# A change to a kernel

A Trainium2 kernel in raw Bass. Each change is traced through the code before it is run; then its result is given, and at the end why.

## The inputs

From the reference program:

~~~python
kernel_name = 'mk_gnn_ffn_d2_gnn_r8_1fa3ff'
~~~

The reference program's inputs, by name, type and shape:

~~~text
x: float32 [3750, 512]
src: int32 [60000]
dst: int32 [60000]
edge_type_8: int32 [60000]
edge_weight: float32 [60000]
L0_gnn_Wfc: float32 [8, 64, 512]
L0_gnn_Wa: float32 [8, 128]
L0_gnn_w1: float32 [256, 512]
L0_gnn_b1: float32 [256]
L0_gnn_w2: float32 [512, 256]
L0_gnn_b2: float32 [512]
L0_gnn_ln_g: float32 [512]
L0_gnn_ln_b: float32 [512]
L0_ffn_gate_weight: float32 [512, 16]
L0_ffn_w1: float32 [16, 512, 512]
L0_ffn_b1: float32 [16, 512]
L0_ffn_w2: float32 [16, 512, 512]
L0_ffn_b2: float32 [16, 512]
L1_gnn_W: float32 [512, 512]
L1_gnn_a_src: float32 [8, 64]
L1_gnn_a_dst: float32 [8, 64]
L1_gnn_et_emb: float32 [8, 8]
L1_gnn_ln_gamma: float32 [512]
L1_gnn_ln_beta: float32 [512]
L1_ffn_Wr: float32 [8, 512]
L1_ffn_br: float32 [8]
L1_ffn_W1: float32 [8, 512, 256]
L1_ffn_b1: float32 [8, 256]
L1_ffn_W2: float32 [8, 256, 512]
L1_ffn_b2: float32 [8, 512]
~~~

## The kernel

This version passes the check below. Parts that the changes do not touch are left out, as marked.

~~~python
from contextlib import ExitStack
import concourse.bass as bass
from concourse import mybir
F32 = mybir.dt.float32
BF16 = mybir.dt.bfloat16
I32 = mybir.dt.int32
ALU = mybir.AluOpType
ACT = mybir.ActivationFunctionType
AX = mybir.AxisListType.X
P = 128
N = 3750
D = 512
# ... lines 13 to 15 left out
H, DH = 8, 64
E = 60000
CH = 16
GE = 256
J = GE // P
# ... lines 21 to 23 left out
NG = EPAD // GE
NGR = -(-E // GE)
SB = 2 * GE
TBLK = 4
HT = NT // 2
STEPS = NGR + NT - 1
RING = 6
MS = 3
# ... lines 32 to 52 left out
assert NT % TB == 0 and MT % TB == 0 and NT % CB == 0 and STEPS % RING == 0 and PQ * Q0 == CAP and NG >= NGR and P * CH * GC * J == EPAD
# ... lines 54 to 68 left out
def wait_here(eng, sem, value, passed):
    eng.wait_ge(sem, value)
    eng.sem_inc(passed, 1)
def bcast_last(ap, n):
    return ap.unsqueeze(len(ap.shape)).to_broadcast([*ap.shape, n])
class Core:
    pass
def setup(k, I):
    nc = k.nc
    with ExitStack() as ctx:
# ... lines 79 to 84 left out
        dst_i = sb("dst_i", [P, NG * J], I32)
        lo_i = sb("lo_i", [P, NG * J], I32)
        lo = sb("lo", [P, NG * J], BF16)
        hi = sb("hi", [P, NG * J], BF16)
# ... lines 89 to 100 left out
        kk = sb("kk", [P, STEPS], F32)
# ... lines 102 to 105 left out
        steps_i = sb("steps_i", [P, 2, STEPS], I32)
        kg = sb("kg", [P, NT - 1], F32)
        group_at = sb("group_at", [P, NGR], F32)
        freed = sb("freed", [P, NGR], F32)
        ck = sb("ck", [P, STEPS], F32)
        q7 = sb("q7", [P, P], F32)
        spread_at = sb("spread_at", [P, HT * H + P], F32)
        src_i = sb("src_i", [P, NG * J], I32)
        part_i = sb("part_i", [P, 2, NG * J], I32)
        part = sb("part", [P, 2, NG * J], BF16)
# ... lines 116 to 118 left out
        NOH = NG * J // TO
        with nc.Block() as block:
# ... lines 121 to 134 left out
            def _(pool):
# ... lines 136 to 147 left out
                g.iota(k.iota[:, :], pattern=[[1, P]], base=0, channel_multiplier=0, allow_small_or_imprecise_dtypes=True)
                g.iota(k.tile_iota[:, :], pattern=[[1, NT]], base=0, channel_multiplier=0, allow_small_or_imprecise_dtypes=True)
                g.iota(dump[:, :], pattern=[[P, NT]], base=EPAD, channel_multiplier=1, allow_small_or_imprecise_dtypes=True)
                g.iota(gate_i[:, :], pattern=[[0, 1]], base=0, channel_multiplier=1)
                g.iota(kk[:, :], pattern=[[1, STEPS]], base=0, channel_multiplier=0, allow_small_or_imprecise_dtypes=True)
                g.iota(g256[:, :], pattern=[[GE, NGR - 1]], base=GE, channel_multiplier=0, allow_small_or_imprecise_dtypes=True)
                g.iota(group_at[:, :], pattern=[[1, NGR]], base=0, channel_multiplier=0, allow_small_or_imprecise_dtypes=True)
                g.iota(spread_at[:, :], pattern=[[1, HT * H + P]], base=-HT * H, channel_multiplier=0, allow_small_or_imprecise_dtypes=True)
                g.iota(q7[:, :], pattern=[[0, CH], [1, H]], base=0, channel_multiplier=0, allow_small_or_imprecise_dtypes=True)
                g.iota(k.node[:, :], pattern=[[P, NT]], base=0, channel_multiplier=1, allow_small_or_imprecise_dtypes=True)
                chain(g.iota(shifts[:, :], pattern=[[-1, 30]], base=29, channel_multiplier=0))
        with nc.Block() as block:
            @block.sync
            def _(sp):
                sp.wait_ge(parts_ready, 1)
                sp.dma_start(k.src_lo.rearrange("(p n) -> p n", p=P), part[:, 0, :]).then_inc(parts_stored, 16)
                sp.dma_start(k.src_hi.rearrange("(p n) -> p n", p=P), part[:, 1, :]).then_inc(parts_stored, 16)
                sp.wait_ge(parts_stored, 32)
            @block.vector
            def _(dve):
                v = nc.vector
                chain = Chain(dve, chain_sem)
                v.tensor_single_scalar(part_i[:, 0, :], src_i[:, :], P - 1, ALU.bitwise_and)
                chain(v.tensor_single_scalar(part_i[:, 1, :], src_i[:, :], 7, ALU.logical_shift_right))
                v.tensor_copy(part[:, :, :], part_i[:, :, :]).then_inc(parts_ready, 1)
                v.tensor_copy(k.iota_bf[:, :], k.iota[:, :])
                v.tensor_copy(k.pid[:, :], gate_i[:, :])
                v.tensor_tensor(k.bits[:, :], one_i[:, :], shifts[:, :], ALU.logical_shift_left)
                v.tensor_scalar(k.valid[:, :], k.node[:, :], float(N), None, ALU.is_lt)
                v.tensor_copy(k.dst_groups[:, :], dst_i[:, :])
                v.memset(ones_row[:, :], 1.0)
                v.memset(k.eps[:, :], EPS)
                v.tensor_single_scalar(pmod_i[:, 0:1], gate_i[:, :], H - 1, ALU.bitwise_and)
                v.tensor_single_scalar(pmod_i[:, 1:2], gate_i[:, :], 3, ALU.logical_shift_right)
                chain(v.tensor_single_scalar(lo_i[:, :], dst_i[:, :], P - 1, ALU.bitwise_and))
                v.tensor_copy(lo[:, :], lo_i[:, :])
                chain(v.tensor_copy(pmod[:, :], pmod_i[:, :]))
                v.tensor_scalar(k.spread[:, :], spread_at[:, :], pmod[:, 0:1], None, ALU.is_equal)
                v.tensor_copy(k.half_tile[:, 0:1], pmod[:, 1:2])
                v.tensor_scalar(k.half_tile[:, 1:2], pmod[:, 1:2], float(HT), None, ALU.add)
                v.tensor_scalar(k.head_sel[:, :], k.iota[:, 0:H], pmod[:, 0:1], None, ALU.is_equal)
                v.tensor_scalar(k.head_sel_t[:, :], q7[0:H, :], k.pid[0:H, 0:1], None, ALU.is_equal)
                v.tensor_scalar(k.chunk_sel[:, 1:CH + 1], k.iota[:, 0:CH], pmod[:, 1:2], None, ALU.is_equal)
                chain(v.tensor_single_scalar(lo_i[:, :], dst_i[:, :], 7, ALU.logical_shift_right))
                chain(v.tensor_copy(hi[:, :], lo_i[:, :]))
                for b in range(NOH):
                    if b >= 2:
                        dve.wait_ge(onehots_used, b - 1)
                    w = slice(b * TO, b * TO + TO)
                    v.tensor_tensor(oh_lo[:, b % 2], bcast_last(lo[:, w], P), k.iota_bf[:, :].unsqueeze(1).to_broadcast([P, TO, P]), ALU.is_equal)
                    v.tensor_tensor(oh_hi[:, b % 2], bcast_last(hi[:, w], NT), k.iota_bf[:, 0:NT].unsqueeze(1).to_broadcast([P, TO, NT]),
                                    ALU.is_equal).then_inc(onehots_ready, 1)
                dve.wait_ge(onehots_used, NOH)
                v.tensor_copy(hist[:, :], k.ps[0][:, 0:NT]).then_inc(dve_done, 1)
                dve.wait_ge(dve_done, 1)
                v.tensor_scalar(empty[:, :], hist[:, :], 0.0, None, ALU.is_equal)
                dve.wait_ge(pe_done, 1)
                chain(v.tensor_tensor_scan(incl[:, :], ones_row[:, :], k.ps[2][:, 0:NT], 0.0, ALU.mult, ALU.add))
                chain(v.tensor_tensor(first[:, :], incl[:, :], k.ps[2][:, 0:NT], ALU.subtract))
                chain(v.tensor_tensor(first[:, :], first[:, :], k.ps[1][:, 0:NT], ALU.add))
                chain(v.tensor_tensor(dump[:, :], dump[:, :], first[:, :], ALU.subtract))
                chain(v.tensor_tensor(dump[:, :], dump[:, :], empty[:, :], ALU.mult))
                chain(v.tensor_tensor(first[:, :], dump[:, :], first[:, :], ALU.add))
                v.tensor_copy(k.first_edge[:, :], first[:, :])
                for t in range(NT - 1):
                    chain(v.tensor_scalar(cmp[:, :], g256[:, :], incl[:, t:t + 1], 0.0, ALU.is_lt, ALU.add, accum_out=kt[:, t:t + 1]))
                v.tensor_scalar(freed[:, :], group_at[:, :], 1.0, None, ALU.add)
                v.tensor_copy(kg[0:1, :], kt[0:1, :])
                chain(v.memset(ck[:, :], 0.0))
                chain(v.tensor_tensor(kt[:, :], kt[:, :], k.tile_iota[:, 0:NT - 1], ALU.add))
                for t in range(NT - 1):
                    v.scalar_tensor_tensor(freed[0:1, :], group_at[0:1, :], kg[0:1, t:t + 1], freed[0:1, :], ALU.is_ge, ALU.add)
                    chain(v.scalar_tensor_tensor(ck[:, :], kk[:, :], kt[:, t:t + 1], ck[:, :], ALU.is_gt, ALU.add))
                v.tensor_copy(steps_i[:, 1, :], ck[:, :])
                v.tensor_scalar(k.neg_base[:, :], ck[:, :], -float(P), None, ALU.mult)
                v.memset(k.zero_bf[:, :], 0.0)
                chain(v.tensor_tensor(kk[:, :], kk[:, :], ck[:, :], ALU.subtract))
                chain(v.tensor_copy(steps_i[:, 0, :], kk[:, :]))
                v.memset(k.step_tile[:, 0:LATE], 0)
                v.tensor_copy(k.group_freed[:, :], freed[0:1, :])
                v.tensor_copy(k.step_group[:, :], steps_i[0:1, 0, :])
                chain(v.tensor_copy(k.step_tile[:, LATE:], steps_i[0:1, 1, :]))
            @block.tensor
            def _(pe):
                for b in range(NOH):
                    pe.wait_ge(onehots_ready, b + 1)
                    for t in range(TO):
                        mm = nc.tensor.matmul(k.ps[0][:, 0:NT], oh_lo[:, b % 2, t, :], oh_hi[:, b % 2, t, :],
                                              start=(b == 0 and t == 0), stop=(b == NOH - 1 and t == TO - 1))
                    mm.then_inc(onehots_used, 1)
                pe.wait_ge(dve_done, 1)
                nc.tensor.matmul(k.ps[1][:, 0:NT], k.before[:, :], hist[:, :], start=True, stop=True)
                nc.tensor.matmul(k.ps[2][:, 0:NT], k.ones[:, :], hist[:, :], start=True, stop=True).then_inc(pe_done, 1)
def layer_stats(k, name):
    nc = k.nc
    with ExitStack() as ctx:
        sem = lambda n: nc.alloc_semaphore(name=name + n)
        chain_sem, var_ready, std_ready = sem("chain"), sem("var_ready"), sem("std_ready")
        bn = ctx.enter_context(nc.sbuf_tensor(name + "bn", [P, NT, 6], F32))
        std = ctx.enter_context(nc.sbuf_tensor(name + "std", [P, NT], F32))
        with nc.Block() as block:
            @block.vector
            def _(dve):
                chain = Chain(dve, chain_sem)
                for t in range(NT):
                    ins = nc.vector.bn_stats(bn[:, t, :], k.x[:, t, :])
                chain(ins)
                for t in range(NT):
                    ins = nc.vector.bn_aggr(k.mv[:, t, :], bn[:, t, :])
                ins.then_inc(var_ready, 1)
                dve.wait_ge(std_ready, 1)
                nc.vector.reciprocal(k.rstd[:, :], std[:, :])
            @block.scalar
            def _(act):
                act.wait_ge(var_ready, 1)
                nc.scalar.activation(std[:, :], k.mv[:, :, 1], ACT.Sqrt, bias=k.eps[:, 0:1]).then_inc(std_ready, 1)
def normalise(k, out, t):
    return k.nc.vector.tensor_scalar(out, k.x[:, t, :], k.mv[:, t, 0:1], k.rstd[:, bass.ds(t, 1)], ALU.subtract, ALU.mult)
def project(k, name, w_dram, a_src_dram, a_dst_dram):
    nc = k.nc
    with ExitStack() as ctx:
        sem = lambda n: nc.alloc_semaphore(name=name + n)
        sb = lambda n, s, d: ctx.enter_context(nc.sbuf_tensor(name + n, s, d))
        w = sb("w", [P, KC, D], F32)
        a_b = sb("a_b", [P, 2, D], F32)
        hn = sb("hn", [P, 2, D], F32)
        hn_t = sb("hn_t", [P, 2, KC, P], F32)
        z = sb("z", [P, 2, D], F32)
        za = sb("za", [P, 2, 2, D], F32)
        loaded, chain_sem, hn_ready, hn_turned, hn_t_ready, z_ready, z_copied, z_scored, z_stored, z_free, s_stored = (
            sem("loaded"), sem("chain"), sem("hn_ready"), sem("hn_turned"), sem("hn_t_ready"), sem("z_ready"),
            sem("z_copied"), sem("z_scored"), sem("z_stored"), sem("z_free"), sem("s_stored"))
        with nc.Block() as block:
            @block.sync
            def _(sp):
# ... lines 283 to 285 left out
                sp.sem_inc(z_free, 2)
                with sp.Fori(0, NT // 2) as i:
                    for u in range(2):
# ... lines 289 to 291 left out
                        sp.sem_inc(z_free, 1)
# ... lines 293 to 296 left out
            def _(dve):
# ... lines 298 to 300 left out
                dve.sem_inc(z_scored, 2)
# ... lines 302 to 319 left out
            def _(act):
                def turn(n, u):
                    act.wait_ge(hn_turned, n + 1)
                    nc.scalar.copy(hn_t[:, u, :, :].rearrange("p c n -> p (c n)"), k.ps[u][:, :]).then_inc(hn_t_ready, 1)
                def body(i, last):
                    for u in range(2):
# ... lines 326 to 330 left out
                        nc.scalar.copy(z[:, u, :], k.ps[2 + u][:, :]).then_inc(z_copied, 1)
# ... lines 332 to 355 left out
def edge_softmax(k, name, layer, I):
    nc = k.nc
    slope = 0.01 if layer == 0 else 0.2
    with ExitStack() as ctx:
# ... lines 360 to 366 left out
        run_max = k.alpha
# ... lines 368 to 371 left out
        onehot = sb("onehot", [P, 2, SB], F32)
        masked = sb("masked", [P, 2, 2, SB], F32)
        g_s = sb("g_s", [P, J, CH, H], F32)
        g_d = sb("g_d", [P, J, CH, H], F32)
        idx = sb("idx", [P, J, CH], I32)
# ... lines 377 to 385 left out
        idx_ready, gathered, g_turned, g_copied = [sem(f"idx_ready{j}") for j in range(J)], [sem(f"gathered{j}") for j in range(J)], sem("g_turned"), sem("g_copied")
# ... lines 387 to 392 left out
        ev = e[:, :].rearrange("q (g j p) -> q g j p", g=GC, j=J)
# ... lines 394 to 400 left out
        with nc.Block() as block:
            @block.sync
            def _(sp):
# ... lines 404 to 410 left out
                sp.sem_inc(mask_done, NR)
# ... lines 412 to 423 left out
            def _(pool):
# ... lines 425 to 427 left out
                with pool.Fori(0, GC - G0) as g:
                    for j in range(J):
# ... lines 430 to 434 left out
            def _(dve):
                v = nc.vector
                chain = Chain(dve, chain_sem)
                with dve.Fori(0, TBLK) as b:
                    for c in range(CH + 1):
                        if c < CH:
                            dve.wait_ge(rows_loaded[c % NR], b * (32 * CH // NR) + 32 * (c // NR + 1))
                            v.tensor_scalar(onehot[:, c % 2, :], lo_row[:, c % NR, :], k.pid[:, 0:1], None, ALU.is_equal).then_inc(onehot_ready, 1)
                        if c >= 1:
                            u = (c - 1) % 2
                            dve.wait_ge(selected, b * CH + c)
                            for half in range(2):
                                ins = v.scalar_tensor_tensor(masked[0:HT * H, u, half, :], hi_row[0:HT * H, (c - 1) % NR, :],
                                                             k.half_tile[0:HT * H, half:half + 1], k.ps[4 + 2 * u + half][0:HT * H, :],
                                                             ALU.is_equal, ALU.mult)
                            ins.then_inc(mask_done, 1)
                dve.wait_ge(meta, 16 * n_meta)
                v.tensor_tensor(same_prev[:, :], same_prev[:, :].bitcast(I32), t[:, :].bitcast(I32), ALU.is_equal)
                chain(v.tensor_tensor(same_next[:, :], same_next[:, :].bitcast(I32), t[:, :].bitcast(I32), ALU.is_equal))
                v.tensor_reduce(pen[:, 0:1], same_prev[:, :], AX, ALU.min)
                chain(v.tensor_reduce(pen[:, 1:2], same_next[:, :], AX, ALU.min))
                if layer == 1:
# ... lines 457 to 459 left out
                    for kind in range(8):
                        chain(v.tensor_scalar(t[:, :], kinds, float(kind), et[:, kind:kind + 1], ALU.is_equal, ALU.mult))
                        chain(v.tensor_tensor(mod[:, :], mod[:, :], t[:, :], ALU.add))
            @block.tensor
            def _(pe):
                pe.sem_inc(g_copied, 1)
                pe.sem_inc(d_copied, 1)
                pe.sem_inc(block_copied, 1)
                table = k.s_src[:, :, :].rearrange("p (a t) h -> p a (t h)", a=2)
                def body(b, gathers, dsts, last):
                    for c in range(CH + 1):
                        if c < CH:
                            pe.wait_ge(onehot_ready, b * CH + (c + 1))
                            for half in range(2):
                                mm = nc.tensor.matmul(k.ps[4 + 2 * (c % 2) + half][0:HT * H, :], table[:, half, :], onehot[:, c % 2, :], start=True, stop=True)
# ... lines 475 to 481 left out
                            if c % 4 == 3 and c // 4 < dsts:
# ... lines 483 to 485 left out
                                for j in range(J):
# ... lines 487 to 499 left out
            def _(act):
                first = k.first_scores[0:EPAD].rearrange("(c g j p) h -> g j p c h", c=CH, g=GC, j=J)
                def load_dst(g):
                    for j in range(J):
                        act.dma_start(g_d[:, j, :, :], first[g, j]).then_inc(d_loaded, 16)
                def copy_idx(m, j):
                    nc.scalar.copy(idx[:, j, :], k.src_chunks[:, bass.ds((m + G0 * J) * CH, CH)]).then_inc(idx_ready[j], 1)
# ... lines 507 to 510 left out
                def body(b, gathers, dsts, last):
                    for r in range(4):
                        if r < gathers:
                            act.wait_ge(g_turned, b * 4 + (r + 1))
                            nc.scalar.copy(ev[:, G0 + b * 2 + r // 2, r % 2, :], k.ps[0][:, 0:P]).then_inc(g_copied, 1)
                            if not last:
                                copy_idx(b * 4 + (r + 2), r % 2)
                        if r < dsts:
                            act.wait_ge(d_turned, b * 4 + (r + 1))
                            nc.scalar.copy(dv[:, b * 4 + r, :], k.ps[1][:, 0:2 * P]).then_inc(d_copied, 1)
# ... lines 521 to 523 left out
                    nc.scalar.copy(e[:, bass.ds(b * SB, SB)], k.ps[2][:, :]).then_inc(block_copied, 1)
# ... lines 525 to 557 left out
                    dve.wait_ge(from_pe, turns[0])
                    chain(v.tensor_tensor(back[:, :], k.ps[0][:, 0:CH], k.chunk_sel[:, 1:CH + 1], ALU.mult))
                    chain(v.tensor_reduce(init[:, :], back[:, :], AX, ALU.add))
                    chain(v.tensor_tensor_scan(o, s_, x_, init[:, 0:1], op0, op1))
                if layer == 1:
                    dve.wait_ge(loaded, 16 * CH)
                    chain(v.tensor_tensor(mod[:, :], mod[:, :], t[:, :], ALU.mult))
                scan(t, same_prev, d, False, False)
                chain(v.tensor_tensor(e[:, :], e[:, :], t[:, :], ALU.add))
                chain(v.scalar_tensor_tensor(e[:, :], e[:, :], slope, e[:, :], ALU.mult, ALU.max))
                if layer == 1:
                    chain(v.tensor_tensor(e[:, :], e[:, :], mod[:, :], ALU.mult))
                chain(v.tensor_scalar(d[:, :], same_prev[:, :], 1.0, BIG, ALU.subtract, ALU.mult))
                scan(t, d, e, False, True)
                chain(v.tensor_scalar(d[:, :], same_next[:, :], 1.0, BIG, ALU.subtract, ALU.mult))
                chain(v.tensor_copy(run_max[:, :], t[:, :]))
                scan(t, d, run_max, True, True)
                if layer == 1:
                    chain(v.tensor_scalar(t[:, :], t[:, :], 0.0, None, ALU.max))
                v.tensor_tensor(e[:, :], e[:, :], t[:, :], ALU.subtract).then_inc(to_act, 1)
            @block.scalar
            def _(act):
                act.wait_ge(to_act, 1)
                nc.scalar.activation(e[:, :], e[:, :], ACT.Exp).then_inc(from_act, 1)
            @block.tensor
            def _(pe):
                for n in range(3):
                    pe.wait_ge(to_pe, 2 * n + 1)
                    nc.tensor.matmul(k.ps[0][0:H, 0:2 * CH], k.head_sel[:, :], cc[:, :, :].rearrange("p a c -> p (a c)"),
                                     start=True, stop=True).then_inc(from_pe, 1)
                    pe.wait_ge(to_pe, 2 * n + 2)
                    nc.tensor.matmul(k.ps[0][:, 0:CH], k.head_sel_t[:, :], rows[:, 0, :], start=True, stop=True).then_inc(from_pe, 1)
        av = k.alpha[:, :].rearrange("p (c g j h) -> p c g j h", c=CH, g=GC, j=J)
        TURNS = GC * J
        TR = 6
        with nc.Block() as block:
            @block.tensor
            def _(pe):
                for n in range(TURNS):
                    if n >= TR:
                        pe.wait_ge(back_out, n - TR + 1)
                    nc.tensor.transpose(k.ps[n % TR][:, 0:P], e[:, n * P:(n + 1) * P], k.ident[:, :]).then_inc(back_pe, 1)
            @block.scalar
            def _(act):
                ag = av.rearrange("p c g j h -> p (g j) c h")
                with act.Fori(0, TURNS // TR) as i:
                    for u in range(TR):
                        act.wait_ge(back_pe, i * TR + (u + 1))
                        nc.scalar.copy(ag[:, i * TR + u, :, :], k.ps[u][:, 0:P].rearrange("p (c h) -> p c h", c=CH)).then_inc(back_out, 1)
def aggregate(k, name, layer):
    nc = k.nc
    with ExitStack() as ctx:
        sem = lambda n: nc.alloc_semaphore(name=name + n)
        sb = lambda n, s, d: ctx.enter_context(nc.sbuf_tensor(name + n, s, d))
        rel = sb("rel", [P, RING, J], F32)
        alp = sb("alp", [P, RING, J * H], F32)
        zg = sb("zg", [P, SLOTS, J, D], F32)
        msg = sb("msg", [P, MS, J, D], F32)
        onehot = sb("onehot", [P, MS, J, P], F32)
        prepared, msg_ready, summed, evicted, cleared, chain_sem = (
            sem("prepared"), sem("msg_ready"), sem("summed"), sem("evicted"), sem("cleared"), sem("chain"))
        group_ready, slot_free = sem("group_ready"), sem("slot_free")
        gathered = [sem(f"gathered{r}") for r in range(SLOTS)]
# ... lines 621 to 626 stand in the diff
            def _(act):
                def evict(n):
                    act.wait_ge(evicted, n + 1)
                    t = act.value_load(k.step_tile[0:1, bass.ds(n, 1)], min_val=0, max_val=NT - 1)
                    nc.scalar.copy(k.acc_all[:, bass.ds(t, 1), :].rearrange("p a d -> p (a d)"),
                                   flat[:, bass.ds(((t + (NBK - 1)) & (NBK - 1)) * 512, 512)]).then_inc(evicted, 1)
                act.sem_inc(evicted, 1)
                act.wait_ge(cleared, 1)
                with act.Fori(0, ROUNDS) as i:
                    for r in range(RING):
                        g = act.value_load(k.step_group[0:1, bass.ds(i * RING + r, 1)], min_val=0, max_val=NGR - 1)
# ... lines 638 to 644 stand in the diff
                    act.wait_ge(summed, STEPS + r + 2)
                    evict(STEPS + r)
                act.wait_ge(summed, STEPS + RING)
                nc.scalar.copy(k.acc_all[:, NT, :], k.ps[(NT - 1) % NBK]).then_inc(evicted, 1)
                act.wait_ge(evicted, STEPS + LATE + 2)
            @block.gpsimd
            def _(pool):
                for g in range(NGR):
                    r = g % SLOTS
                    if g >= SLOTS:
                        pool.wait_ge(slot_free, g - SLOTS + 1)
                    for j in range(J):
                        n = g * J + j
                        pool.indirect_dma_start(zg[:, r, j, :], None, k.z_rows[:, :],
                                                bass.IndirectOffsetOnAxis(k.src_groups[:, n:n + 1], 0)).then_inc(gathered[r], 16)
            @block.sync
            def _(sp):
                def free(n):
                    steps = sp.value_load(k.group_freed[0:1, n:n + 1], min_val=1, max_val=STEPS)
                    sp.wait_ge(msg_ready, steps)
                    sp.sem_inc(slot_free, 1)
                for g in range(NGR):
                    sp.wait_ge(gathered[g % SLOTS], (g // SLOTS + 1) * (16 * J))
                    sp.sem_inc(group_ready, 1)
                    if AHEAD <= g < AHEAD + NGR - SLOTS:
                        free(g - AHEAD)
            @block.vector
# ... lines 672 to 678 stand in the diff
                        g = dve.value_load(k.step_group[0:1, bass.ds(i * RING + r, 1)], min_val=0, max_val=NGR - 1)
# ... lines 680 to 690 stand in the diff
                    chain(v.tensor_scalar(k.den_inv[:, :], k.ps[NBK][:, 0:NT * H], 1e-30, None, ALU.max))
                else:
                    chain(v.tensor_scalar(k.den_inv[:, :], k.ps[NBK][:, 0:NT * H], 1e-10, None, ALU.add))
                chain(v.reciprocal(k.den_inv[:, :], k.den_inv[:, :]))
            @block.tensor
            def _(pe):
                def open_bank(at):
                    nc.tensor.matmul(flat[:, at], k.zero_bf[:, :], k.zero_bf[:, 0:2], start=True, stop=True, skip_group_check=True)
                pe.wait_ge(cleared, 1)
                pe.sem_inc(summed, RING)
                open_bank(slice(0, 2))
                open_bank(slice(den, den + 2))
                with pe.Fori(0, ROUNDS) as i:
                    for r in range(RING):
                        m = r % MS
                        t = pe.value_load(k.step_tile[0:1, bass.ds(i * RING + (r + LATE), 1)], min_val=0, max_val=NT - 1)
                        pe.wait_ge(evicted, i * RING + (r + LATE))
                        open_bank(bass.ds(((t + 1) & (NBK - 1)) * 512, 2))
                        pe.wait_ge(msg_ready, i * RING + (r + 1))
                        for j in range(J):
                            nc.tensor.matmul(flat[:, bass.ds((t & (NBK - 1)) * 512, 512)], onehot[:, m, j, :], msg[:, m, j, :],
                                             start=False, stop=True, skip_group_check=True)
                            mm = nc.tensor.matmul(flat[:, bass.ds(t * H + den, H)], onehot[:, m, j, :], alp[:, r, j * H:(j + 1) * H],
                                                  start=False, stop=True, skip_group_check=True)
                        mm.then_inc(summed, 1)
class Batches:
    def __init__(self, eng, body, chain=None, per=0):
        with eng.Fori(0, NB // 2 - 1) as i:
            if chain is not None:
                chain.enter(i, 2 * per)
            body(i * 2, 0, False)
            body(i * 2 + 1, 1, False)
        if chain is not None:
            chain.leave(NB // 2 - 1)
        body(NB - 2, 0, False)
        body(NB - 1, 1, True)
def batch_std(k, act, mv, std, var_ready, std_ready, n):
    act.wait_ge(var_ready, n + 1)
    k.nc.scalar.activation(std, mv, ACT.Sqrt, bias=k.eps[:, 0:1]).then_inc(std_ready, 1)
def norm_batch(k, dve, chain, passed, r, stat, mv, var_ready):
    v = k.nc.vector
    for j in range(TB):
        ins = v.bn_stats(stat[:, j, :], r[:, j, :])
    chain(ins)
    dve.sem_inc(passed, 1)
    for j in range(TB):
        ins = v.bn_aggr(mv[:, j, :], stat[:, j, :])
    ins.then_inc(var_ready, 1)
def scale_batch(k, dve, chain, r, mv, std, std_ready, scaled, n):
    v = k.nc.vector
    dve.wait_ge(std_ready, n + 1)
    chain(v.reciprocal(std, std))
    for j in range(TB):
        ins = v.tensor_scalar(r[:, j, :], r[:, j, :], mv[:, j, 0:1], std[:, j:j + 1], ALU.subtract, ALU.mult)
    ins.then_inc(scaled, 1)
def add_batch(k, pool, chain, r, gain, offset, scaled, n):
    g = k.nc.gpsimd
    rows = lambda a: a.unsqueeze(1).to_broadcast([P, TB, D])
    pool.wait_ge(scaled, n + 1)
    chain(g.tensor_tensor(r, r, rows(gain), ALU.mult))
    chain(g.tensor_tensor(r, r, rows(offset), ALU.add))
    return g.tensor_tensor(k.x[:, bass.ds(n * TB, TB), :], k.x[:, bass.ds(n * TB, TB), :], r, ALU.add)
def finish_layer0(k, I):
    nc = k.nc
    name = "fin0_"
    with ExitStack() as ctx:
        sem = lambda n: nc.alloc_semaphore(name=name + n)
        sb = lambda n, s, d: ctx.enter_context(nc.sbuf_tensor(name + n, s, d))
        F = DFF0 // P
        passed = sem("passed")
        w1 = sb("w1", [P, KC, DFF0], F32)
        w2 = sb("w2", [P, F, D], F32)
        b1 = sb("b1", [P, F], F32)
        rowp = sb("rowp", [P, 3, D], F32)
        y = sb("y", [P, TB, D], F32)
        hn = sb("hn", [P, TB, D], F32)
        ex = sb("ex", [P, TB, D], F32)
        res = sb("res", [P, 2, TB, D], F32)
        y_t = sb("y_t", [P, KC, BT], F32)
        h_t = k.alpha[:, 0:F * BT].rearrange("p (f n) -> p f n", f=F)
        stat = sb("stat", [P, 2, TB, 6], F32)
        mv = sb("mv", [P, 2, TB, 2], F32)
        std = sb("std", [P, 2, TB], F32)
        loaded, chain_sem, pool_chain, min_ready, exp_ready, y_ready, y_turned, y_t_ready, h_ready, h_done, o_ready, var_ready, std_ready, scaled, x_added, sums_read = (
            sem(n) for n in ("loaded", "chain", "pool_chain", "min_ready", "exp_ready", "y_ready", "y_turned", "y_t_ready", "h_ready",
                             "h_done", "o_ready", "var_ready", "std_ready", "scaled", "x_added", "sums_read"))
        with nc.Block() as block:
# ... lines 778 to 791 left out
            def _(dve):
                v = nc.vector
                chain = Chain(dve, chain_sem)
                def lower(n):
                    a = k.acc[:, bass.ds(n * TB, TB), :].rearrange("p t (h d) -> p (t h) d", h=H)
                    chain(v.tensor_tensor(a, a, bcast_last(k.den_inv[:, bass.ds(n * (TB * H), TB * H)], DH), ALU.mult))
                    v.tensor_scalar(ex[:, :, :], k.acc[:, bass.ds(n * TB, TB), :], 0.0, None, ALU.min).then_inc(min_ready, 1)
# ... lines 799 to 815 left out
                def body(n, s, last):
# ... lines 817 to 822 left out
                    dve.sem_inc(sums_read, 1)
# ... lines 824 to 826 left out
                dve.sem_inc(y_turned, TB)
                dve.sem_inc(sums_read, 1)
                dve.sem_inc(x_added, 2)
# ... lines 830 to 833 left out
            def _(act):
# ... lines 835 to 838 left out
                def turn(n):
                    for j in range(TB):
                        act.wait_ge(y_turned, n * TB + (j + 1 + TB))
                        nc.scalar.copy(y_t[:, :, j * P:(j + 1) * P], k.ps[j][:, :].rearrange("p (c n) -> p c n", c=KC)).then_inc(y_t_ready, 1)
# ... lines 843 to 879 left out
def finish_layer1(k, I):
    nc = k.nc
    name = "fin1_"
    with ExitStack() as ctx:
# ... lines 884 to 893 left out
        with nc.Block() as block:
# ... lines 895 to 899 left out
            def _(dve):
                v = nc.vector
                chain = Chain(dve, chain_sem)
                def front(n, s):
# ... lines 904 to 906 left out
                    a = k.acc[:, bass.ds(n * TB, TB), :].rearrange("p t (h d) -> p (t h) d", h=H)
                    chain(v.tensor_tensor(a, a, bcast_last(k.den_inv[:, bass.ds(n * (TB * H), TB * H)], DH), ALU.mult))
                    chain(v.tensor_tensor(res[:, s], res[:, s], k.acc[:, bass.ds(n * TB, TB), :], ALU.add))
# ... lines 910 to 914 left out
                dve.sem_inc(x_added, 2)
# ... lines 916 to 927 left out
def router_logits(k, name, w_dram, n_out, logits, x_rows=False, zero_rows=None):
    nc = k.nc
    with ExitStack() as ctx:
# ... lines 931 to 939 left out
        with nc.Block() as block:
            @block.sync
            def _(sp):
# ... lines 943 to 951 left out
                if x_rows:
                    sp.dma_start(k.x_rows.rearrange("(t p) d -> p t d", p=P), k.x[:, :, :]).then_inc(x_done, 16)
                    rows = k.hn_rows.rearrange("(i j p) d -> i p j d", j=TB, p=P)
                    with sp.Fori(0, NB) as i:
# ... lines 956 to 958 left out
                        sp.sem_inc(hn_stored, 1)
# ... lines 960 to 967 left out
            def _(dve):
                dve.sem_inc(hn_stored, 1)
                dve.sem_inc(hn_t_ready, TB)
# ... lines 971 to 977 left out
            def _(act):
                with act.Fori(0, NB) as i:
                    for j in range(TB):
                        act.wait_ge(turned, i * TB + (j + 1))
                        nc.scalar.copy(hn_t[:, j, :], k.ps[j][:, :]).then_inc(hn_t_ready, 1)
                    for j in range(TB):
                        act.wait_ge(scored, i * TB + (j + 1))
                        nc.scalar.copy(logits[:, i * TB + j, :], k.ps[3 + j][:, 0:n_out]).then_inc(logits_copied, 1)
            @block.tensor
            def _(pe):
                pe.wait_ge(loaded, 16)
                pe.sem_inc(logits_copied, TB)
# ... lines 990 to 1001 left out
def choose_tokens(k, I):
    nc = k.nc
    name = "choose_"
    with ExitStack() as ctx:
# ... lines 1006 to 1032 left out
        with nc.Block() as block:
            @block.vector
            def _(dve):
# ... lines 1036 to 1039 left out
                v.tensor_tensor(logits[:, :, :], logits[:, :, :], bcast_last(red[:, :], E0), ALU.subtract).then_inc(to_act, 1)
# ... lines 1041 to 1047 left out
                chain(v.tensor_tensor(by_expert, logits[:, :, :], bcast_last(red[:, :], E0), ALU.mult))
                chain(v.tensor_tensor(by_expert, by_expert, bcast_last(k.valid[:, :], E0), ALU.mult))
                chain(v.tensor_tensor(by_expert, by_expert, bcast_last(vm1[:, :], E0), ALU.add))
                per = 6
                with dve.Fori(0, 30) as b:
                    chain.enter(b, per)
                    bit = k.bits[:, bass.ds(b, 1)].to_broadcast([P, E0])
                    chain(v.tensor_tensor(cand[:, :], thr[:, :], bit, ALU.bitwise_or))
                    chain(v.tensor_tensor(at_least[:, :, :], aff[:, :, :], bcast_last(cand[:, :].bitcast(F32), NT), ALU.is_ge))
                    chain(v.tensor_reduce(count[:, :], at_least[:, :, :], AX, ALU.add))
                    dve.sem_inc(to_pe, 1)
# ... lines 1059 to 1063 left out
                level = bcast_last(thr[:, :].bitcast(F32), NT)
                v.tensor_tensor(sel[:, 0, :, :], aff[:, :, :], level, ALU.is_gt)
                chain(v.tensor_tensor(sel[:, 1, :, :], aff[:, :, :], level, ALU.is_equal))
                dve.sem_inc(to_pe, 1)
# ... lines 1068 to 1078 left out
                chain(v.tensor_tensor(incl[:, 1], incl[:, 1], bcast_last(count[:, :], NT), ALU.add))
# ... lines 1080 to 1094 left out
                v.tensor_tensor(in_quarter[:, :, :, :].rearrange("p e t q -> p (e t) q"), bcast_last(flat(tmp_q), Q0),
                                k.iota[:, 0:Q0].unsqueeze(1).to_broadcast([P, W, Q0]), ALU.is_equal)
                chain(v.scalar_tensor_tensor(place[:, :, :], tmp_q, -float(PQ), pos[:, :, :], ALU.mult, ALU.add))
                v.tensor_tensor(by_quarter[:, :, :, :, :].rearrange("p e t q f -> p (e t) q f"),
                                bcast_last(in_quarter[:, :, :, :].rearrange("p e t q -> p (e t) q"), 5),
# ... lines 1100 to 1115 left out
        with nc.Block() as block:
            @block.vector
            def _(dve):
                v = nc.vector
                dve.sem_inc(list_summed, 2)
                with dve.Fori(0, E0 // 2) as i:
                    for u in range(2):
                        dve.wait_ge(list_summed, i * 2 + (u + 1))
                        at = place[:, :, :].rearrange("p e t -> p (e t)")[:, bass.ds((i * 2 + u) * NT, NT)]
                        v.tensor_tensor(placed[:, u], bcast_last(at, PQ), k.iota_bf[:, 0:PQ].unsqueeze(1).to_broadcast([P, NT, PQ]),
                                        ALU.is_equal).then_inc(placed_ready, 1)
            @block.tensor
            def _(pe):
                pe.sem_inc(list_copied, 2)
                with pe.Fori(0, E0 // 2) as i:
                    for u in range(2):
                        pe.wait_ge(placed_ready, i * 2 + (u + 1))
                        pe.wait_ge(list_copied, i * 2 + (u + 1))
                        for t in range(NT):
                            mm = nc.tensor.matmul(k.ps[u][0:PQ, 0:Q0 * 5], placed[:, u, t, :],
                                                  by_quarter[:, bass.ds(i * 2 + u, 1), t, :, :].rearrange("p a q f -> p (a q f)"),
# ... lines 1137 to 1139 left out
            def _(act):
                with act.Fori(0, E0 // 2) as i:
                    for u in range(2):
                        act.wait_ge(list_summed, i * 2 + (u + 3))
                        nc.scalar.copy(listed[:, bass.ds(i * 2 + u, 1), :, :].rearrange("p a q f -> p (a q f)"),
# ... lines 1145 to 1155 left out
def experts0(k, I):
# ... lines 1157 to 1160 left out
    with ExitStack() as ctx:
# ... lines 1162 to 1181 left out
        b1_col = lambda e, f: b1[:, :, :].rearrange("p e f -> p (e f)")[:, bass.ds(e * F + f, 1)]
        gate_col = lambda e, q: k.slot_gate[:, :, :].rearrange("p e q -> p (e q)")[:, bass.ds(e * Q0 + q, 1)]
# ... lines 1184 to 1188 left out
        with nc.Block() as block:
# ... lines 1190 to 1201 left out
            def _(pool):
# ... lines 1203 to 1207 left out
                def body(i, last):
                    for u in range(U):
# ... lines 1210 to 1217 left out
                        pool.sem_inc(added_all, 1)
# ... lines 1219 to 1222 left out
            def _(dve):
# ... lines 1224 to 1227 left out
                dve.sem_inc(added_all, U)
                dve.sem_inc(y_done, U * Q0)
                def body(i, last):
                    for u in range(U):
                        e = i * U + u
                        dve.wait_ge(added_all, i * U + (u + 1))
                        v.tensor_copy(add_tok[:, u, :], tokens[:, bass.ds(e * Q0, Q0)]).then_inc(add_tok_ready, 1)
                        dve.wait_ge(w_loaded[u], i * 48 + 48)
                        for q in range(Q0):
                            dve.wait_ge(y_ready, i * (U * Q0) + (u * Q0 + q + 1 + U * Q0))
                            if q == 0 and not last:
                                v.tensor_copy(gather_tok[:, u, :], tokens[:, bass.ds(e * Q0 + U * Q0, Q0)]).then_inc(gather_tok_ready, 1)
# ... lines 1240 to 1247 left out
            def _(act):
                def take(n):
                    for q in range(Q0):
                        act.wait_ge(turned, n * Q0 + (q + 1))
                        nc.scalar.copy(xg_t[:, :, q * PQ:(q + 1) * PQ],
# ... lines 1253 to 1264 left out
            def _(pe):
# ... lines 1266 to 1289 left out
                pe.sem_inc(y_ready, U * Q0)
# ... lines 1291 to 1297 left out
def route1(k, I):
    nc = k.nc
    name = "route1_"
    with ExitStack() as ctx:
# ... lines 1302 to 1310 left out
        both = sb("both", [P, E1, NT], F32)
# ... lines 1312 to 1331 left out
        with nc.Block() as block:
# ... lines 1333 to 1336 left out
            def _(pool):
                g = nc.gpsimd
                g.iota(tile_at[:, :], pattern=[[P, MT]], base=0, channel_multiplier=0, allow_small_or_imprecise_dtypes=True)
                g.iota(dump[:, :], pattern=[[P, 2]], base=MT * P, channel_multiplier=1, allow_small_or_imprecise_dtypes=True).then_inc(consts, 1)
            @block.vector
            def _(dve):
# ... lines 1343 to 1350 left out
                v.tensor_tensor(lg[:, :, :], lg[:, :, :], bcast_last(red[:, :], E1), ALU.subtract).then_inc(to_act, 1)
# ... lines 1352 to 1354 left out
                chain(v.tensor_tensor(lg[:, :, :], lg[:, :, :], bcast_last(red[:, :], E1), ALU.mult))
# ... lines 1356 to 1366 left out
                v.tensor_tensor(k.weights[:, :, :], top[:, :, 0:2], bcast_last(red[:, :], 2), ALU.mult)
                expert = k.iota[:, 0:E1].unsqueeze(1).to_broadcast([P, NT, E1])
                for s in range(2):
                    ins = v.tensor_tensor(oh[:, s, :, :], expert, bcast_last(top_f[:, s, :], E1), ALU.is_equal)
                chain(ins)
                for s in range(2):
                    ins = v.tensor_tensor(oh[:, s, :, :], oh[:, s, :, :], bcast_last(k.valid[:, :], E1), ALU.mult)
# ... lines 1374 to 1388 left out
                chain(v.tensor_tensor(slot_e[:, :, :].rearrange("p t e -> p e t"), incl[:, :, :], bcast_last(n_f[:, :], NT), ALU.add))
# ... lines 1390 to 1412 left out
        with nc.Block() as block:
            @block.vector
            def _(dve):
                v = nc.vector
                dve.sem_inc(slot_free, 2)
# ... lines 1418 to 1431 left out
            def _(sp):
                with sp.Fori(0, NT // 2) as i:
                    for u in range(2):
                        sp.wait_ge(scattered[u], i * 32 + 32)
                        sp.sem_inc(slot_free, 1)
def experts1(k, I):
    nc = k.nc
    name = "exp1_"
    with ExitStack() as ctx:
# ... lines 1441 to 1455 left out
        R = MT // TB
        with nc.Block() as block:
            @block.sync
            def _(sp):
# ... lines 1460 to 1463 left out
                sp.sem_inc(turned, TB)
# ... lines 1465 to 1470 left out
            def _(pool):
                rows = k.slot_out[0:MT * P].rearrange("(t p) d -> t p d", p=P)
                pool.sem_inc(y_free, TB)
                with pool.Fori(0, R) as i:
# ... lines 1475 to 1478 left out
                    pool.sem_inc(y_free, TB)
            @block.vector
            def _(dve):
                v = nc.vector
                dve.wait_ge(loaded, 64)
                with dve.Fori(0, R) as i:
                    expert = [dve.value_load(k.tile_expert[0:1, bass.ds(i * TB + j, 1)], min_val=0, max_val=E1 - 1) for j in range(TB)]
                    for j in range(TB):
                        dve.wait_ge(g_ready, i * TB + (j + 1))
                        v.tensor_tensor(h[:, j, :], k.ps[3 + j][:, 0:DFF1], b1[:, bass.ds(expert[j], 1), :].rearrange("p a n -> p (a n)"),
                                        ALU.add).then_inc(h_ready, 1)
                    for j in range(TB):
                        dve.wait_ge(y_ready, i * TB + (j + 1))
                        dve.wait_ge(y_free, i * TB + (j + 1))
                        v.tensor_tensor(y[:, j, :], k.ps[3 + j][:, :], b2[:, bass.ds(expert[j], 1), :].rearrange("p a n -> p (a n)"),
                                        ALU.add).then_inc(y_done, 1)
            @block.scalar
            def _(act):
                with act.Fori(0, R) as i:
                    for j in range(TB):
                        act.wait_ge(turned, i * TB + (j + 1 + TB))
                        nc.scalar.copy(x_t[:, j, :, :].rearrange("p c n -> p (c n)"), k.ps[j][:, :]).then_inc(x_t_ready, 1)
# ... lines 1501 to 1503 left out
                    for j in range(TB):
                        act.wait_ge(h_turned, i * TB + (j + 1))
                        nc.scalar.copy(h_t[:, j, :, :].rearrange("p c n -> p (c n)"), k.ps[j][:, 0:DFF1]).then_inc(h_t_ready, 1)
            @block.tensor
            def _(pe):
                pe.wait_ge(loaded, 64)
                pe.sem_inc(y_done, TB)
                with pe.Fori(0, R) as i:
                    expert = [pe.value_load(k.tile_expert[0:1, bass.ds(i * TB + j, 1)], min_val=0, max_val=E1 - 1) for j in range(TB)]
# ... lines 1513 to 1517 left out
                    for j in range(TB):
                        pe.wait_ge(x_t_ready, i * TB + (j + 1))
                        pe.wait_ge(y_done, i * TB + (j + 1))
                        for c in range(KC):
                            mm = nc.tensor.matmul(k.ps[3 + j][:, 0:DFF1], x_t[:, j, c, :], w1[:, bass.ds(expert[j], 1), c, :].rearrange("p a n -> p (a n)"),
# ... lines 1523 to 1529 left out
                    for j in range(TB):
                        pe.wait_ge(h_t_ready, i * TB + (j + 1))
                        for f in range(F1):
                            mm = nc.tensor.matmul(k.ps[3 + j][:, :], h_t[:, j, f, :], w2[:, bass.ds(expert[j], 1), f, :].rearrange("p a n -> p (a n)"),
                                                  start=(f == 0), stop=(f == F1 - 1))
                        mm.then_inc(y_ready, 1)
def combine1(k, out):
    nc = k.nc
    name = "combine_"
    with ExitStack() as ctx:
# ... lines 1540 to 1546 left out
        R = NT // CB
        with nc.Block() as block:
# ... lines 1549 to 1572 left out
            def _(sp):
                with sp.Fori(0, R - 1) as i:
                    sp.wait_ge(x_done, i * CB + CB)
                    sp.dma_start(out[0:(R - 1) * CB * P, :].rearrange("(i j p) d -> i p j d", j=CB, p=P)[i],
                                 k.x[:, bass.ds(i * CB, CB), :]).then_inc(stored, 16)
# ... lines 1578 to 1582 left out
def build(nc, I, out):
    k = Core()
    k.nc = nc
    with ExitStack() as ctx:
        sb = lambda n, s, d: ctx.enter_context(nc.sbuf_tensor(n, s, d))
        k.banks = ctx.enter_context(nc.psum_tensor("bank", [P, 8, 512], F32))
        k.ps = [k.banks[:, b, :] for b in range(8)]
# ... lines 1590 to 1602 left out
        k.before = sb("before", [P, P], F32)
        k.iota = sb("iota", [P, P], F32)
# ... lines 1605 to 1617 left out
        k.step_group = sb("step_group", [1, STEPS], I32)
        k.step_tile = sb("step_tile", [1, LATE + STEPS], I32)
        k.group_freed = sb("group_freed", [1, NGR], I32)
        k.zero_bf = sb("zero_bf", [P, P], BF16)
        k.neg_base = sb("neg_base", [P, STEPS], F32)
        k.src_groups = sb("src_groups", [P, NG * J], I32)
        k.dst_groups = sb("dst_groups", [P, NG * J], F32)
        k.src_chunks = sb("src_chunks", [P, NG * J], I32)
# ... lines 1626 to 1638 left out
        for layer in range(2):
# ... lines 1640 to 1642 left out
            with ExitStack() as gnn:
                k.alpha = gnn.enter_context(nc.sbuf_tensor(f"alpha{layer}", [P, NG * J * H], F32))
# ... lines 1645 to 1658 left out
def kernel(**inputs):
# ... lines 1660 to 1666 left out
    by_group = lambda v: v.reshape(CH, GC, J, P).transpose(3, 0, 1, 2).reshape(P, -1)
    by_chunk = lambda v: v.reshape(CH, GC, J, P).transpose(3, 1, 2, 0).reshape(P, -1)
    arrays = {
# ... lines 1670 to 1675 left out
        "L0_gnn_a_src": a["L0_gnn_Wa"][:, :DH].reshape(-1), "L0_gnn_a_dst": a["L0_gnn_Wa"][:, DH:].reshape(-1),
# ... lines 1677 to 1689 left out
    I = {n: nc.dram_tensor("in_" + n, v.shape, mb.dt.from_np(v.dtype), kind="ExternalInput").ap() for n, v in arrays.items()}
# ... lines 1691 to 1694 left out
~~~

## The check

Each version is built for the chip and then run in the instruction-level simulator with its race detector on. The run must end, and the outputs must be finite and agree with the reference within bounds. A version can fail by a data race, a semaphore race, a deadlock, NaN or inf, wrong values, a read of memory that it has not written, or a refusal by the build. The simulator fills memory that was never written with NaN and refuses most reads of bytes that still belong to an earlier tile.

## Change 1, to the kernel above

~~~diff
--- before.py
+++ after.py
@@ -621,6 +621,8 @@
         ROUNDS = STEPS // RING
         flat = k.banks[:, :, :].rearrange("p b n -> p (b n)")
         den = NBK * 512
+        lanes = k.ps[5][:, 0:P]
+        scale = k.ps[6][:, 0:RING * J * H].rearrange("p (r n) -> p r n", r=RING)
         zslots = zg[:, :, :, :].rearrange("p r j d -> p r (j d)")
         with nc.Block() as block:
             @block.scalar
@@ -638,7 +640,8 @@
                         act.wait_ge(summed, i * RING + (r + 1))
                         nc.scalar.activation(rel[:, r, :], k.dst_groups[:, bass.ds(g * J, J)], ACT.Identity,
                                              bias=k.neg_base[:, bass.ds(i * RING + r, 1)])
-                        nc.scalar.copy(alp[:, r, :], k.alpha[:, bass.ds(g * (J * H), J * H)]).then_inc(prepared, 1)
+                        nc.scalar.copy(alp[:, r, :], k.alpha[:, bass.ds(g * (J * H), J * H)])
+                        nc.scalar.copy(scale[:, r, :], k.alpha[:, bass.ds(g * (J * H), J * H)]).then_inc(prepared, 1)
                         act.wait_ge(summed, i * RING + (r + 2))
                         evict(i * RING + r)
                 for r in range(LATE):
@@ -672,7 +675,9 @@
             def _(dve):
                 v = nc.vector
                 v.memset(k.banks[:, 0:NBK, :], 0.0)
+                v.tensor_copy(lanes, k.iota[:, :])
                 v.memset(k.ps[NBK], 0.0).then_inc(cleared, 1)
+                dve.wait_ge(cleared, 1)
                 with dve.Fori(0, ROUNDS) as i:
                     for r in range(RING):
                         m = r % MS
@@ -680,11 +685,11 @@
                         dve.wait_ge(summed, i * RING + (r + 1 + RING - MS))
                         dve.wait_ge(prepared, i * RING + (r + 1))
                         for j in range(J):
-                            v.tensor_scalar(onehot[:, m, j, :], k.iota[:, :], rel[:, r, j:j + 1], None, ALU.is_equal)
+                            v.tensor_scalar(onehot[:, m, j, :], lanes, rel[:, r, j:j + 1], None, ALU.is_equal)
                         dve.wait_ge(group_ready, g + 1)
                         z = zslots[:, bass.ds(g & (SLOTS - 1), 1), :].rearrange("p a (q d) -> p (a q) d", d=DH)
                         v.tensor_tensor(msg[:, m, :, :].rearrange("p j (h d) -> p (j h) d", h=H), z,
-                                        bcast_last(alp[:, r, :], DH), ALU.mult).then_inc(msg_ready, 1)
+                                        bcast_last(scale[:, r, :], DH), ALU.mult).then_inc(msg_ready, 1)
                 chain = Chain(dve, chain_sem)
                 dve.wait_ge(summed, STEPS + RING)
                 if layer == 0:
~~~

### Trace

1. The hunks, all in `aggregate`:
- Hunk 1 names two PSUM views: `lanes` is bank 5, [128, 128] fp32; `scale` is bank 6, [128, RING, J*H] = [128, 6, 16] fp32, columns 0 to 95.
- Hunk 2 adds a ScalarE copy of the `k.alpha` slice into `scale[:, r, :]` and moves the `prepared` increment from the `alp` copy to it.
- Hunk 3 adds `v.tensor_copy(lanes, k.iota[:, :])` between the two memsets and `dve.wait_ge(cleared, 1)` after them.
- Hunk 4 makes the one-hot read `lanes` and the `msg` product read `scale`.

2. Are banks 5 and 6 free? The ring uses banks 0 to NBK-1 and `den` bank NBK. The line setting NBK is left out. The mask `& (NBK - 1)` needs a power of two and `k.ps[NBK]` needs NBK < 8, so NBK is at most 4. `open_bank` reaches only banks 0 to NBK, so TensorE never touches 5 or 6.

3. Operand legality. Both new writes are fp32, a 4-byte dtype. `tensor_scalar` has one PSUM tensor input, `lanes`, with the pointer scalar `rel` in SBUF. `tensor_tensor` has `z` in SBUF and `scale` in PSUM, one PSUM input. 128 and 96 columns fit a bank of 512. These operands are legal.

4. `lanes`: written once by VectorE, read only by VectorE. The increment of `cleared` sits on the memset after the copy, and the Trainium skill ("PSUM — Partial Sum Buffer") gives the VectorE queue as strict FIFO, with engine-attached increments firing on completion. `dve.wait_ge(cleared, 1)` precedes the first read. Bank 5 has a single engine in this block.

5. `alp` without its own increment. ScalarE issues `rel`, `alp`, `scale` in that order and `prepared` rides on the last. TensorE reads `alp[:, r]` after `pe.wait_ge(msg_ready, n + 1)`, with n = i*RING + r; that count comes from the product that follows `dve.wait_ge(prepared, n + 1)`. The chain still covers `alp` through the later instruction in the same strict FIFO queue.

6. `scale`, first read and slot reuse by address. `summed` starts at 6 through `pe.sem_inc(summed, RING)` and is 6 + completed steps. VectorE step n reads slot n % 6 after `prepared` ≥ n+1, so slot r is written first. ScalarE step n waits `summed` ≥ n+1, which means TensorE finished step n-6. For n = 6: `summed` ≥ 7, TensorE step 0 done, which waited `msg_ready` ≥ 1, the product that read slot 0. By address the ring is ordered, and the last trip follows the same offset.

7. `scale` by bank. All six slots lie in bank 6, on all 128 partitions. The Trainium skill ("PSUM — Partial Sum Buffer") states that two engines on one bank and quadrant at once collide even on disjoint columns, and that the guard must be by bank and quadrant, not by address. Is ScalarE's write of slot 1 ordered against VectorE's read of slot 0?
- ScalarE step 0: `summed` ≥ 1 passes at 6; it writes columns 0 to 15; `prepared` = 1.
- `act.wait_ge(summed, 2)` passes at 6. `evict(0)` waits `evicted` ≥ 1, met by `act.sem_inc(evicted, 1)`.
- ScalarE step 1: `summed` ≥ 2 passes; it writes columns 16 to 31; `prepared` = 2.
- VectorE step 0: `summed` ≥ 0+1+6-3 = 4 passes, `prepared` ≥ 1, `group_ready` ≥ g+1, then it reads columns 0 to 15.
No wait of ScalarE step 1 depends on `msg_ready`, and VectorE step 0 waits only for `prepared` ≥ 1, not 2. `group_ready` comes from the gathers through the sync engine and carries nothing of ScalarE. The two accesses are unordered.

8. Middle and last trips. At n = 100 VectorE reads slot 4 after `prepared` ≥ 101. ScalarE step 101 needs `summed` ≥ 102, TensorE step 95, so only VectorE step 95 is known to be done. ScalarE writes for steps up to 105 (`summed` ≥ 106, TensorE step 99) need nothing from VectorE step 100. The unordered pair recurs on every step except the last, STEPS-1, which has no later write.

9. Semaphores. `prepared` still gains one per step. `cleared` has one increment and now three waiters at 1. No count changes and no new cycle forms, since the new wait follows its own increment.

10. Weighing. Values by address are right: `scale` holds the same numbers as `alp`, `lanes` the same as `k.iota`. Operands are legal and no deadlock appears. The one fault is the ScalarE write and VectorE read of bank 6 that no semaphore orders, present from steps 0 and 1 of the first layer. How finely the race detector tracks PSUM the Trainium skill does not say. The forecast is a PSUM bank conflict reported as a data race.

Verdict before the run: it fails with a data race (chance of passing: 14 in 100).

### Result

The version failed with a data race.

~~~text
PsumBankConflict: PSUM bank conflict (core 0): Activation WRITE(bank) and the earlier DVE READ(bank) both use PSUM bank 6, partitions 0-31, and nothing orders them: the earlier instruction is DVE instruction #643 and engine Activation is only synchronized with DVE instructions through #640.
Prior Instruction I-7813 : DVE TensorTensor out=[dt.float32@aggregate0_msg_set:[[3072, 128], [1, 1024]]] in=[dt.float32@aggregate0_zg_set:R[DVE_tmp_7820][[8192, 128], [1, 1024]], dt.float32@bank_set+3072:[[4096, 128], [1, 16], [0, 64]]] op=AluOpType.mult  update:S[aggregate0_msg_ready]++1
Current Instruction I-2766 : ACT TensorCopy out=[dt.float32@bank_set+3088:[[4096, 128], [1, 16]]] in=[dt.float32@alpha0_set:R[Activation_tmp_2764][[3840, 128], [1, 16]]]  update:S[aggregate0_prepared]++1
~~~

## Trying a fix

Step 7 found this fault. The message's Activation write at `bank_set+3088` is `scale[:, 1, :]`, bank 6 columns 16 to 31; DVE instruction #643 reads +3072, slot 0, and Activation knows DVE only through #640. ScalarE needs a wait on `msg_ready` for the previous product before each `scale` write.

~~~diff
--- before.py
+++ after.py
@@ -642,4 +642,5 @@
                                              bias=k.neg_base[:, bass.ds(i * RING + r, 1)])
                         nc.scalar.copy(alp[:, r, :], k.alpha[:, bass.ds(g * (J * H), J * H)])
+                        act.wait_ge(msg_ready, i * RING + r)
                         nc.scalar.copy(scale[:, r, :], k.alpha[:, bass.ds(g * (J * H), J * H)]).then_inc(prepared, 1)
                         act.wait_ge(summed, i * RING + (r + 2))
~~~

ScalarE write n follows VectorE product n-1, and product n follows write n, so bank 6 alternates. The new risk is a cycle: TensorE step n needs `evicted` at n+LATE, hence at most ScalarE step n+3 and VectorE step n+2, whose `summed` wait n+6 needs only TensorE step n-1. This uses LATE at most 5, as the last `summed` wait in the LATE loop requires. The count is tight but closes, so passing is likely. Chance of passing: 90 in 100.

The patched version passed the check.

The run confirms that the added wait on `msg_ready` removes the conflict and that no deadlock follows in the simulator; the patched version was not run on a chip. The patch cures the fault and keeps both PSUM operands. It gives up most of ScalarE's run-ahead: the `scale` copy of step n, and the eviction after it, now wait for VectorE's product of step n-1. By the bound in step 2, bank 7 is unused in `aggregate`; alternating the slots between banks 6 and 7 could restore part of it. The cycle count made before the run rests on left-out lines: it takes LATE from the bound that the last `summed` wait gives, and it does not follow the gathers, whose SLOTS and AHEAD are not printed. The absence of a deadlock rests on the run.

## Why change 1 failed

The rule comes from the Trainium skill ("PSUM — Partial Sum Buffer"): two engines may not access one bank and 32-partition quadrant at once, even on disjoint columns. Before the change the product read `alp` in SBUF, where the `summed` wait kept each slot's rewrite after that slot's last read, and other slots needed no order.

A chip would be harmed when the accesses overlap: that page reports error status 1004 and wrong data for colliding readers.

The trace in hindsight. Step 7 decided it. Step 2 rested on the left-out line setting NBK and bounded it at 4 from the mask and `k.ps[NBK]`; the patched run, which found no conflict in banks 5 and 6, fits that bound but does not show the value of NBK. The doubt in step 10 is settled: between two engines, the detector tracks PSUM by bank and quadrant. The VectorE numbers also fit: `act.wait_ge(cleared, 1)` orders ScalarE after the memset that increments `cleared`, and with J = 2 the product of step 0 is the third VectorE compute instruction after that memset (two one-hots, then the product). The patched version keeps every wait of the change and ended, which bears out step 9's finding of no new cycle.

To carry over. When a ring buffer written by one engine and read by another moves from SBUF into PSUM, check the waits per bank and quadrant rather than per slot: where slots share a bank and quadrant, each access by one engine must be ordered against each access by the other, whichever slots they touch. Here that means the writer also waits for the latest read of any slot in the bank.
